# A change to a kernel

A Trainium2 kernel in Tile for eight cores. Each change is traced through the code before it is run; then its result is given, and at the end why.

## The inputs

From the reference program:

~~~python
kernel_name = 'mk_vit_tower_d1_tok_img768_r4_e5d518'
~~~

The reference program's inputs, by name, type and shape, before any split over the cores:

~~~text
x: bfloat16 [16, 2, 128, 128]
L0_tok_proj_w: bfloat16 [192, 512]
L0_tok_proj_b: bfloat16 [192]
L0_tok_pos_emb: bfloat16 [1, 64, 192]
L0_attn_in_proj_w: bfloat16 [768, 192]
L0_attn_conv_w: bfloat16 [384, 1, 4]
L0_attn_conv_b: bfloat16 [384]
L0_attn_x_proj_w: bfloat16 [80, 384]
L0_attn_dt_proj_w: bfloat16 [384, 48]
L0_attn_dt_proj_b: bfloat16 [384]
L0_attn_A_log: bfloat16 [384, 16]
L0_attn_D: bfloat16 [384]
L0_attn_out_proj_w: bfloat16 [192, 384]
L0_attn_alpha: bfloat16 [384]
L0_attn_feature_gating: bfloat16 [384]
L0_ffn_gate_w: bfloat16 [8, 192]
L0_ffn_w1: bfloat16 [8, 512, 192]
L0_ffn_w2: bfloat16 [8, 192, 512]
L0_ffn_w3: bfloat16 [8, 512, 192]
L0_ffn_ws1: bfloat16 [512, 192]
L0_ffn_ws2: bfloat16 [192, 512]
L0_ffn_ws3: bfloat16 [512, 192]
~~~

## The kernel

This version passes the check below.

~~~python
import concourse.bass as bass
import concourse.tile as tile
from concourse import mybir
from concourse.masks import make_identity
BF = mybir.dt.bfloat16
F32 = mybir.dt.float32
U32 = mybir.dt.uint32
ALU = mybir.AluOpType
AF = mybir.ActivationFunctionType
D = 192
I = 384
NS = 16
R = 48
T = 64
TOK = 128
HID = 512
E = 8
EPS = 1e-5
def input_shard_spec():
    return {"x": (("core_a", "core_b", "hbm"), None, None, None)}
def _windows(src2d, rows):
    return [src2d[0:rows, 0:128], src2d[0:rows, 64:192]]
def kernel(tc, ins, outs):
    nc = tc.nc
    x = ins["x"]
    proj_w, proj_b, pos = ins["L0_tok_proj_w"], ins["L0_tok_proj_b"], ins["L0_tok_pos_emb"]
    in_proj_w, conv_w, conv_b = ins["L0_attn_in_proj_w"], ins["L0_attn_conv_w"], ins["L0_attn_conv_b"]
    x_proj_w, dt_proj_w, dt_proj_b = ins["L0_attn_x_proj_w"], ins["L0_attn_dt_proj_w"], ins["L0_attn_dt_proj_b"]
    A_log, Dp, out_proj_w = ins["L0_attn_A_log"], ins["L0_attn_D"], ins["L0_attn_out_proj_w"]
    alpha, fg = ins["L0_attn_alpha"], ins["L0_attn_feature_gating"]
    gate_w = ins["L0_ffn_gate_w"]
    w1, w2, w3 = ins["L0_ffn_w1"], ins["L0_ffn_w2"], ins["L0_ffn_w3"]
    ws1, ws2, ws3 = ins["L0_ffn_ws1"], ins["L0_ffn_ws2"], ins["L0_ffn_ws3"]
    out = outs[0]
    with (
        tc.sbuf_pool(name="const", bufs=1) as cp,
        tc.sbuf_pool(name="work", bufs=1) as wp,
        tc.sbuf_pool(name="rot", bufs=3) as rp,
        tc.psum_pool(name="psA", bufs=6) as pq,
        tc.psum_pool(name="psB", bufs=2) as pgen,
        tc.manual_schedule(),
    ):
        def q(name, shape=(128, 512), dt=F32):
            return pq.tile(list(shape), dt, name=name, tag="q")
        def gen(name, shape, dt=F32):
            return pgen.tile(list(shape), dt, name=name, tag="gen")
        ident = cp.tile([128, 128], BF, name="ident")
        make_identity(nc, ident[:])
        def warm(n, t=None):
            t = q("warm") if t is None else t
            for _ in range(n):
                nc.tensor.matmul(t[:, 0:128], lhsT=ident[:], rhs=ident[:], start=True, stop=True)
        xs = wp.tile([64, 8, 8, 16], BF, name="xs")
        nc.sync.dma_start(out=xs[:].rearrange("r p w q -> r (p w q)"), in_=x[:, :, :, :].rearrange("b c h w -> (b c h w)").rearrange("(r f) -> r f", f=1024))
        nc.scalar.preload_act_table_set("natural_log_exp_and_others")
        cw_s = cp.tile([128, 3, 4], BF, name="cw_s")
        nc.scalar.dma_start(out=cw_s[:], in_=conv_w[:, 0, :].rearrange("(c p) k -> p c k", p=128))
        alog_s = cp.tile([128, 3, NS], BF, name="alog_s")
        nc.scalar.dma_start(out=alog_s[:], in_=A_log.rearrange("(c p) k -> p c k", p=128))
        posb = cp.tile([65, D], BF, name="posb")
        nc.gpsimd.dma_start(out=posb[0:64, :], in_=pos[0])
        nc.gpsimd.dma_start(out=posb[64:65, :], in_=proj_b[None, :])
        dtw_s = cp.tile([128, 3, R], BF, name="dtw_s")
        nc.gpsimd.dma_start(out=dtw_s[:], in_=dt_proj_w.rearrange("(c p) k -> p c k", p=128))
        xpn = cp.tile([R, I], BF, name="xpn")
        nc.gpsimd.dma_start(out=xpn[:], in_=x_proj_w[0:R, :])
        cb_s = cp.tile([128, 3], BF, name="cb_s")
        nc.gpsimd.dma_start(out=cb_s[:], in_=conv_b.rearrange("(c p) -> p c", p=128))
        gw_s = cp.tile([E, D], BF, name="gw_s")
        projT = cp.tile([128, 4, D], BF, name="projT")
        nc.sync.dma_start_transpose(out=projT[:], in_=proj_w[:, :])
        inT = cp.tile([128, 2, 2 * I], BF, name="inT")
        for j, win in enumerate(_windows(in_proj_w, 2 * I)):
            nc.sync.dma_start_transpose(out=inT[:, j:j + 1, :], in_=win)
        xpT = cp.tile([128, 3, R + 2 * NS], BF, name="xpT")
        nc.sync.dma_start_transpose(out=xpT[:], in_=x_proj_w[:, :])
        def chan(eng, src, name):
            t = cp.tile([128, 3], BF, name=name)
            eng.dma_start(out=t[:], in_=src.rearrange("(c p) -> p c", p=128))
            return t
        dtb_s = chan(nc.gpsimd, dt_proj_b[:], "dtb_s")
        al_s = chan(nc.sync, alpha[:], "al_s")
        d_s = chan(nc.sync, Dp[:], "d_s")
        fg_s = chan(nc.sync, fg[:], "fg_s")
        nc.sync.dma_start(out=gw_s[:], in_=gate_w[:, :])
        def load_pair(a_t, srcs):
            for j in range(2):
                nc.sync.dma_start_transpose(out=a_t[:, j:j + 1, :], in_=srcs[j])
        sT1 = cp.tile([128, 2, HID], BF, name="sT1")
        load_pair(sT1, _windows(ws1, HID))
        sT3 = cp.tile([128, 2, HID], BF, name="sT3")
        load_pair(sT3, _windows(ws3, HID))
        w1T, w3T, w2T = [], [], []
        w1f = w1.rearrange("e h d -> (e h) d")
        w3f = w3.rearrange("e h d -> (e h) d")
        w2f = w2.rearrange("e d h -> (e d) h")
        e0 = 0
        for g, G in enumerate((4, 2, 2)):
            t1 = cp.tile([128, 2, G * HID], BF, name=f"t1_{g}")
            t3 = cp.tile([128, 2, G * HID], BF, name=f"t3_{g}")
            t2 = cp.tile([128, 4, G * D], BF, name=f"t2_{g}")
            load_pair(t1, _windows(w1f[e0 * HID:(e0 + G) * HID], G * HID))
            load_pair(t3, _windows(w3f[e0 * HID:(e0 + G) * HID], G * HID))
            if g == 0:
                sT2 = cp.tile([128, 4, D], BF, name="sT2")
                nc.sync.dma_start_transpose(out=sT2[:], in_=ws2[:, :])
                outT = cp.tile([128, 3, D], BF, name="outT")
                nc.sync.dma_start_transpose(out=outT[:], in_=out_proj_w[:, :])
            nc.sync.dma_start_transpose(out=t2[:], in_=w2f[e0 * D:(e0 + G) * D])
            for i in range(G):
                w1T.append(t1[:, :, i * HID:(i + 1) * HID])
                w3T.append(t3[:, :, i * HID:(i + 1) * HID])
                w2T.append(t2[:, :, i * D:(i + 1) * D])
            e0 += G
        w1T.append(sT1[:]); w3T.append(sT3[:]); w2T.append(sT2[:])
        def diag(out, vals, m):
            nc.gpsimd.affine_select(out=out, in_=vals.unsqueeze(2).to_broadcast([128, m, 128]), compare_op=ALU.is_equal, fill=0.0, base=0,
                                    pattern=[[0, m], [-1, 128]], channel_multiplier=1)
        eps_t = cp.tile([128, 1], F32, name="eps_t")
        nc.vector.memset(eps_t[:], EPS)
        one_t = cp.tile([128, 1], F32, name="one_t")
        nc.vector.memset(one_t[:], 1.0)
        euler = cp.tile([128, E], F32, name="euler")
        nc.vector.memset(euler[:], 2.718281828459045)
        ones = cp.tile([128, 128], BF, name="ones")
        nc.vector.memset(ones[:], 1.0)
        sel = cp.tile([65, 128], BF, name="sel")
        nc.vector.memset(sel[:], 1.0)
        hidpad = wp.tile([128, 3, 2, T + 3], BF, name="hidpad")
        nc.vector.memset(hidpad[:, :, :, 0:3], 0.0)
        c_s = wp.tile([128, 128], BF, name="c_s")
        nc.vector.memset(c_s[:], 0.0)
        xTs = []
        for nm in "12":
            t = wp.tile([128, 2, 128], BF, name="xT" + nm)
            nc.vector.memset(t[0:64, 1, :], 0.0)
            xTs.append(t)
        dA_t = []
        for i in range(4):
            t = wp.tile([128, 8, T], F32, name=f"dA{i}")
            nc.vector.memset(t[:, :, 0:1], 0.0)
            dA_t.append(t)
        for b in range(2):
            nc.vector.tensor_copy(out=sel[0:64, :].rearrange("p (r b m) -> p r b m", r=2, b=2)[:, :, b, :], in_=ident[0:64, 0:64].rearrange("p (m r) -> p r m", r=2))
        pid = cp.tile([64, 2, 32], BF, name="pid")
        nc.vector.tensor_copy(out=pid[:], in_=ident[0:64, 0:64].rearrange("p (g h) -> p h g", h=2))
        csel = cp.tile([128, NS, 128], BF, name="csel")
        nc.vector.tensor_copy(out=csel[:], in_=ident[:, 64:64 + NS].unsqueeze(2).to_broadcast([128, NS, 128]))
        warm(20)
        PTps = [q(f"PTp{r}", [128, 2, 4, 32]) for r in range(2)]
        xr = wp.tile([64, 8, 8, 16], BF, name="xr")
        for a in range(2):
            nc.vector.tensor_copy(out=xr[:, 4 * a:4 * a + 4].rearrange("r w p q -> r p w q"), in_=xs[:, :, 4 * a:4 * a + 4, :])
            for r in range(2):
                for j in range(2):
                    nc.tensor.matmul(PTps[r][:, a, 2 * j:2 * j + 2, :], lhsT=xr[:, 4 * a + 2 * r + j].rearrange("r p q -> r (p q)"), rhs=pid[:], start=True, stop=True)
        PT = wp.tile([128, 4, 128], BF, name="PT")
        for r in range(2):
            (nc.vector.tensor_copy, nc.scalar.copy)[r](out=PT[:, :, r * 64:(r + 1) * 64].rearrange("f k (g a) -> f k g a", a=2), in_=PTps[r][:].rearrange("f a k g -> f k g a"))
        mps = [q("mp", [128, I]) for _ in range(3)]
        dwp = gen("dwp", [R, 3, 128], BF)
        h0p = gen("h0p", [128, D])
        def embed(p, stop):
            nc.tensor.matmul(p[:], lhsT=sel[:], rhs=posb[:], start=True, stop=False)
            for k in range(4):
                nc.tensor.matmul(p[:], lhsT=PT[:, k, :], rhs=projT[:, k, :], start=False, stop=(stop and k == 3))
        warm(4, h0p)
        embed(h0p, True)
        Aex = cp.tile([128, 2, NS], BF, name="Aex")
        nc.scalar.activation(out=Aex[:], in_=alog_s[:, 0:2, :], func=AF.Exp)
        Aex2 = cp.tile([128, NS], F32, name="Aex2")
        nc.scalar.activation(out=Aex2[:], in_=alog_s[:, 2, :], func=AF.Exp)
        warm(2, mps[0])
        for c in range(3):
            nc.tensor.transpose(dwp[:, c, :], dtw_s[:, c, :], ident[:])
        warm(9, mps[0])
        dwT = cp.tile([R, I], BF, name="dwT")
        Cwd = cp.tile([128, 12, 128], BF, name="Cwd")
        diag(Cwd[:], cw_s[:].rearrange("p c k -> p (c k)"), 12)
        Cbd = cp.tile([128, 3, 128], BF, name="Cbd")
        diag(Cbd[:], cb_s[:], 3)
        Adiag = cp.tile([128, 3, NS, 128], BF, name="Adiag")
        for c in range(2):
            diag(Adiag[:, c], Aex[:, c, :], NS)
        Mdt = cp.tile([128, 3, I], BF, name="Mdt")
        iota_i = cp.tile([128, E], mybir.dt.int32, name="iota_i")
        nc.gpsimd.iota(iota_i[:], pattern=[[1, E]], base=0, channel_multiplier=0)
        iota_f = cp.tile([128, E], F32, name="iota_f")
        nc.gpsimd.tensor_copy(out=iota_f[:], in_=iota_i[:])
        def layernorm(src, dst, nm, between=lambda: None):
            st = wp.tile([128, 6], F32, name="st" + nm)
            nc.vector.bn_stats(out=st[:], in_=src)
            hc = wp.tile([128, D], F32, name="h" + nm)
            nc.scalar.copy(out=hc[:], in_=src)
            mv = wp.tile([128, 2], F32, name="mv" + nm)
            nc.vector.bn_aggr(out=mv[:], in_=st[:])
            between()
            lv = wp.tile([128, 1], F32, name="lv" + nm)
            nc.scalar.activation(out=lv[:], in_=mv[:, 1:2], func=AF.Ln, bias=eps_t[:])
            rs = wp.tile([128, 1], F32, name="rs" + nm)
            nc.scalar.activation(out=rs[:], in_=lv[:], func=AF.Exp, scale=-0.5)
            nc.scalar.preload_act_table_set("silu_and_others")
            nc.vector.tensor_scalar(out=dst, in0=hc[:], scalar1=mv[:, 0:1], scalar2=rs[:], op0=ALU.subtract, op1=ALU.mult)
            return hc
        def transpose_x(xn, i):
            p = [(gen if i + j == 0 else q)(f"xTp{i}{j}", [128, 128], BF) for j in range(2)]
            nc.tensor.transpose(p[0][:], xn[:, 0:128], ident[:])
            nc.tensor.transpose(p[1][:], xn[:, 64:192], ident[:])
            s = xTs[i]
            nc.vector.tensor_copy(out=s[:, 0, :], in_=p[0][:])
            nc.vector.tensor_copy(out=s[64:128, 1, :], in_=p[1][64:128, :])
            return s
        xn = wp.tile([128, D], BF, name="xn")
        layernorm(h0p[:], xn[:], "1", lambda: nc.vector.tensor_copy(out=dwT[:], in_=dwp[:].rearrange("r c i -> r (c i)")))
        for c in range(3):
            nc.tensor.matmul(mps[c][:], lhsT=xpn[:, c * 128:(c + 1) * 128], rhs=dwT[:], start=True, stop=True)
            nc.scalar.copy(out=Mdt[:, c, :], in_=mps[c][:])
        xT = transpose_x(xn, 0)
        for c in range(3):
            hp = (gen if c == 2 else q)("hidp", [128, 128])
            for j in range(2):
                nc.tensor.matmul(hp[:], lhsT=inT[:, j, c * 128:(c + 1) * 128], rhs=xT[:, j, :], start=(j == 0), stop=(j == 1))
            nc.vector.tensor_copy(out=hidpad[:, c, :, 3:3 + T].rearrange("p b (m r) -> p r b m", r=2), in_=hp[:].rearrange("p (r b m) -> p r b m", r=2, b=2))
        gatep = gen("gatep", [128, 3, 128])
        for c in range(3):
            cc = 3 + c
            for j in range(2):
                nc.tensor.matmul(gatep[:, c, :], lhsT=inT[:, j, cc * 128:(cc + 1) * 128], rhs=xT[:, j, :], start=(j == 0), stop=(j == 1))
        sg = wp.tile([128, 3, 2, 2, T // 2], BF, name="sg")
        nc.scalar.activation(out=sg[:].rearrange("p c r b m -> p c (r b m)"), in_=gatep[:], func=AF.Silu)
        hB = wp.tile([128, 3, 128], BF, name="hB")
        for c in range(3):
            cvp = q("convp", [128, 2, T])
            for k in range(4):
                nc.tensor.matmul(cvp[:], lhsT=Cwd[:, c * 4 + k, :], rhs=hidpad[:, c, :, k:k + T], start=(k == 0), stop=False)
            nc.tensor.matmul(cvp[:], lhsT=Cbd[:, c, :], rhs=ones[:].rearrange("p (b t) -> p b t", b=2), start=False, stop=True)
            nc.scalar.activation(out=hB[:, c, :], in_=cvp[:].rearrange("p b t -> p (b t)"), func=AF.Silu)
        nc.scalar.preload_act_table_set("natural_log_exp_and_others")
        dtb_f = cp.tile([128, 3], F32, name="dtb_f")
        nc.vector.tensor_copy(out=dtb_f[:], in_=dtb_s[:])
        for n in range(NS):
            nc.vector.tensor_scalar(out=Adiag[:, 2, n, :], in0=ident[:], scalar1=Aex2[:, n:n + 1], scalar2=None, op0=ALU.mult)
        dt = wp.tile([128, 3, 2, T], BF, name="dt")
        u = wp.tile([128, 3, 128], BF, name="u")
        vm = wp.tile([128, 3, 128], F32, name="vm")
        ev = wp.tile([128, 3, 128], F32, name="ev")
        b_s = wp.tile([128, NS], F32, name="b_s")
        dtps = []
        for c in range(3):
            dp = q("dtp", [128, 128])
            for k in range(3):
                nc.tensor.matmul(dp[:], lhsT=Mdt[:, k, c * 128:(c + 1) * 128], rhs=hB[:, k, :], start=(k == 0), stop=(k == 2))
            dtps.append(dp)
            if c == 0:
                bp = gen("bp", [128, NS])
                for k in range(3):
                    nc.tensor.matmul(bp[:], lhsT=hB[:, k, :], rhs=xpT[:, k, R:R + NS], start=(k == 0), stop=(k == 2))
        cpp = gen("cpp", [R + 2 * NS, 128])
        for k in range(3):
            nc.tensor.matmul(cpp[:], lhsT=xpT[:, k, :], rhs=hB[:, k, :], start=(k == 0), stop=(k == 2))
        def sp_in(c):
            nc.vector.tensor_scalar(out=vm[:, c, :], in0=dtps[c][:], scalar1=dtb_f[:, c:c + 1], scalar2=20.0, op0=ALU.add, op1=ALU.min)
        def sp_act(cs):
            nc.scalar.activation(out=ev[:, cs, :], in_=vm[:, cs, :], func=AF.Exp)
            nc.scalar.activation(out=ev[:, cs, :], in_=ev[:, cs, :], func=AF.Ln, bias=one_t[:])
        def sp_dt(c):
            nc.vector.scalar_tensor_tensor(out=dt[:, c].rearrange("p b t -> p (b t)"), in0=dtps[c][:], scalar=dtb_f[:, c:c + 1], in1=ev[:, c, :], op0=ALU.add, op1=ALU.max)
        def sp_al(c):
            nc.vector.tensor_tensor(out=dt[:, c, :, T - 1], in0=dt[:, c, :, T - 1], in1=al_s[:, c:c + 1].to_broadcast([128, 2]), op=ALU.mult)
        def sp_u(c):
            nc.vector.tensor_tensor(out=u[:, c, :], in0=dt[:, c].rearrange("p b t -> p (b t)"), in1=hB[:, c, :], op=ALU.mult)
        uT = wp.tile([128, 3, 128], BF, name="uT")
        ups = {}
        def u_tr(c):
            ups[c] = q("up", [128, 128], BF)
            nc.tensor.transpose(ups[c][:], u[:, c, :], ident[:])
        def u_ev(c):
            (nc.vector.tensor_copy if c == 0 else nc.scalar.copy)(out=uT[:, c, :], in_=ups[c][:])
        Bd = wp.tile([128, NS, 128], BF, name="Bd")
        Dd = cp.tile([128, 3, 128], BF, name="Dd")
        Cb = wp.tile([128, NS, 128], BF, name="Cb")
        sgC = wp.tile([128, 4, 2, 64], BF, name="sgC")
        def emit_C(k):
            t = q("Cp", [128, 4, 128])
            for n in range(4):
                nc.tensor.matmul(t[:, n, :], lhsT=csel[:, k * 4 + n, :], rhs=c_s[:], start=True, stop=True)
            (nc.vector.tensor_copy if k == 3 else nc.scalar.copy)(out=Cb[:, k * 4:(k + 1) * 4, :], in_=t[:])
        yB = wp.tile([128, 3, 128], BF, name="yB")
        units = [(c, h) for c in range(3) for h in range(4)]
        dbs, prs, yps = {}, {}, {}
        def zmm(i):
            c, h = units[i]
            zt = q("zt")
            for n in range(4):
                nc.tensor.matmul(zt[:, n * 128:(n + 1) * 128], lhsT=Adiag[:, c, h * 4 + n, :],
                                 rhs=dt[:, c].rearrange("p b t -> p (b t)"), start=True, stop=True)
            dA = dA_t[i % 4]
            nc.scalar.activation(out=dA[:, :, 1:T], in_=zt[:].rearrange("p (m t) -> p m t", t=T)[:, :, 1:T], func=AF.Exp, scale=-1.0)
        def dbmm(i):
            c, h = units[i]
            db = q("db")
            nc.tensor.matmul(db[:], lhsT=uT[:, c, :], rhs=Bd[:, h * 4:h * 4 + 4, :].rearrange("p n t -> p (n t)"), start=True, stop=True)
            dbs[i] = db
        def scan(i, ns=slice(0, 4)):
            if i not in prs:
                prs[i] = (rp.tile([128, 4, 128], BF, name="S"), rp.tile([128, 4, 128], BF, name="pr"))
            S = prs[i][0][:, ns, :]
            nc.vector.tensor_tensor_scan(out=S.rearrange("p n t -> p (n t)"), data0=dA_t[i % 4][:].rearrange("p (n b) t -> p n b t", b=2)[:, ns].rearrange("p n b t -> p (n b t)"),
                                         data1=dbs[i][:].rearrange("p (n t) -> p n t", n=4)[:, ns, :].rearrange("p n t -> p (n t)"), initial=0.0, op0=ALU.mult, op1=ALU.add)
        def prod(i, ns=slice(0, 4), eng=nc.gpsimd):
            S, pr = prs[i]
            h = units[i][1]
            if i < 11:
                eng.tensor_tensor(out=pr[:, ns, :], in0=S[:, ns, :], in1=Cb[:, h * 4:h * 4 + 4, :][:, ns, :], op=ALU.mult)
            else:
                eng.tensor_tensor(out=pr[:, ns, :].rearrange("p n (r g) -> p n r g", r=2), in0=S[:, ns, :].rearrange("p n (g r) -> p n r g", r=2), in1=sgC[:, ns], op=ALU.mult)
        def ysum(i):
            c, h = units[i]
            if h == 0:
                yps[c] = gen("yp", [128, 128])
                nc.tensor.matmul(yps[c][:], lhsT=Dd[:, c, :], rhs=hB[:, c, :], start=True, stop=False)
            for n in range(4):
                nc.tensor.matmul(yps[c][:], lhsT=ident[:], rhs=prs[i][1][:, n, :], start=False, stop=(i in (3, 7, 10) and n == 3))
        def ygate(c):
            nc.vector.tensor_tensor(out=yB[:, c, :].rearrange("p (r b m) -> p r b m", r=2, b=2), in0=yps[c][:].rearrange("p (b m r) -> p r b m", b=2, r=2), in1=sg[:, c], op=ALU.mult)
        for c in range(3):
            sp_in(c)
            if c == 0:
                nc.vector.tensor_copy(out=b_s[:], in_=bp[:])
        nc.vector.tensor_copy(out=c_s[64:80, :], in_=cpp[64:80, :])
        warm(9)
        emit_C(3)
        warm(8)
        diag(Bd[:, 0:4], b_s[:, 0:4], 4)
        diag(Bd[:, 4:16], b_s[:, 4:16], 12)
        diag(Dd[:], d_s[:], 3)
        nc.gpsimd.tensor_tensor(out=sg[:, :, 1, :, T // 2 - 1], in0=sg[:, :, 1, :, T // 2 - 1], in1=fg_s[:].unsqueeze(2).to_broadcast([128, 3, 2]), op=ALU.mult)
        nc.gpsimd.tensor_tensor(out=sgC[:], in0=Cb[:, 12:16, :].rearrange("p n (g r) -> p n r g", r=2), in1=sg[:, 2].rearrange("p r b m -> p r (b m)").unsqueeze(1).to_broadcast([128, 4, 2, 64]), op=ALU.mult)
        sp_act(slice(0, 1))
        sp_act(slice(1, 3))
        sp_dt(0)
        sp_al(0)
        sp_u(0)
        zmm(0)
        u_tr(0)
        sp_dt(1)
        u_ev(0)
        dbmm(0)
        sp_al(1)
        sp_dt(2)
        sp_u(1)
        sp_al(2)
        sp_u(2)
        zmm(1)
        emit_C(0)
        scan(0)
        prod(0)
        dbmm(1)
        emit_C(1)
        scan(1)
        prod(1)
        zmm(2); dbmm(2)
        u_tr(1)
        u_tr(2)
        u_ev(1)
        u_ev(2)
        emit_C(2)
        zmm(3); dbmm(3)
        scan(2)
        prod(2)
        gwT = cp.tile([128, 2, E], BF, name="gwT")
        for i in range(3, 12):
            if i + 1 < 12:
                zmm(i + 1); dbmm(i + 1)
            ysum(i - 3)
            if i < 11:
                scan(i)
                prod(i, slice(0, 3 if i == 10 else 4))
            if i == 6:
                gwp = q("gwp", [128, 2, E], BF)
                nc.tensor.transpose(gwp[:, 0, :], gw_s[:, 0:128], ident[0:E, 0:E])
                nc.tensor.transpose(gwp[:, 1, :], gw_s[:, 64:192], ident[0:E, 0:E])
                nc.scalar.copy(out=gwT[:], in_=gwp[:])
            if i == 7:
                ygate(0)
            if i == 10:
                ygate(1)
        scan(11, slice(0, 2))
        prod(10, slice(3, 4), nc.vector)
        scan(11, slice(2, 4))
        for ns in (slice(0, 2), slice(2, 4)):
            prod(11, ns, nc.vector)
        ysum(9)
        op_ = gen("op_", [128, D])
        embed(op_, False)
        for c in range(2):
            nc.tensor.matmul(op_[:], lhsT=yB[:, c, :], rhs=outT[:, c, :], start=False, stop=False)
        warm(10)
        ysum(10)
        ygate(2)
        for n in range(4):
            nc.tensor.matmul(op_[:], lhsT=prs[11][1][:, n, :], rhs=outT[:, 2, :], start=False, stop=False)
        nc.tensor.matmul(op_[:], lhsT=yB[:, 2, :], rhs=outT[:, 2, :], start=False, stop=True)
        warm(18)
        xn2 = wp.tile([128, D], BF, name="xn2")
        h2 = layernorm(op_[:], xn2[:], "2")
        x2T = transpose_x(xn2, 1)
        lgp = gen("lgp", [128, E])
        for j in range(2):
            nc.tensor.matmul(lgp[:], lhsT=x2T[:, j, :], rhs=gwT[:, j, :], start=(j == 0), stop=(j == 1))
        lg = wp.tile([128, E], F32, name="lg")
        nc.vector.tensor_copy(out=lg[:], in_=lgp[:])
        m8 = wp.tile([128, 8], F32, name="m8")
        nc.vector.max(out=m8[:], in_=lg[:])
        ms = wp.tile([128, 8], F32, name="ms")
        nc.vector.tensor_scalar(out=ms[:], in0=m8[:], scalar1=m8[:, 0:1], scalar2=None, op0=ALU.subtract)
        e8 = wp.tile([128, 8], F32, name="e8")
        nc.gpsimd.tensor_tensor(out=e8[:], in0=euler[:], in1=ms[:], op=ALU.pow)
        ix = wp.tile([128, 8], U32, name="ix")
        nc.vector.max_index(out=ix[:], in_max=m8[:], in_values=lg[:])
        ixf = wp.tile([128, 2], F32, name="ixf")
        nc.vector.tensor_copy(out=ixf[:], in_=ix[:, 0:2])
        cwt = wp.tile([128, E], F32, name="cwt")
        zs = wp.tile([128, 1], F32, name="zs")
        s2 = wp.tile([128, 1], F32, name="s2")
        den = wp.tile([128, 1], F32, name="den")
        rec = wp.tile([128, 1], F32, name="rec")
        wt = wp.tile([128, 2], F32, name="wt")
        q0 = wp.tile([128, E], F32, name="q0")
        q1 = wp.tile([128, E], F32, name="q1")
        def gate1():
            nc.vector.reduce_sum(out=zs[:], in_=e8[:], axis=mybir.AxisListType.X)
            nc.vector.tensor_tensor(out=s2[:], in0=e8[:, 0:1], in1=e8[:, 1:2], op=ALU.add)
            nc.vector.scalar_tensor_tensor(out=den[:], in0=zs[:], scalar=1e-20, in1=s2[:], op0=ALU.mult, op1=ALU.add)
        def gate2():
            nc.vector.reciprocal(out=rec[:], in_=den[:])
        def gate3():
            nc.vector.tensor_scalar(out=wt[:], in0=e8[:, 0:2], scalar1=rec[:], scalar2=None, op0=ALU.mult)
            nc.vector.tensor_scalar(out=q0[:], in0=iota_f[:], scalar1=ixf[:, 0:1], scalar2=wt[:, 0:1], op0=ALU.is_equal, op1=ALU.mult)
            nc.vector.tensor_scalar(out=q1[:], in0=iota_f[:], scalar1=ixf[:, 1:2], scalar2=wt[:, 1:2], op0=ALU.is_equal, op1=ALU.mult)
            nc.vector.tensor_tensor(out=cwt[:], in0=q0[:], in1=q1[:], op=ALU.add)
        acc = wp.tile([128, D], F32, name="acc")
        mine = wp.tile([128, D], BF, name="mine")
        order = [8] + list(range(8))
        abs_, yp2s = {}, {}
        def up_mm(e, halves=(0,)):
            nh = 2 if e == 7 else 1
            w = HID // nh
            if halves[0] == 0:
                abs_[e] = []
            for k in halves:
                ab = [q(f"ab{a}") for a in range(2)]
                for a, wT in ((0, w1T[e]), (1, w3T[e])):
                    for m in range(w // 128):
                        ms_ = slice(k * w + m * 128, k * w + (m + 1) * 128)
                        for j in range(2):
                            nc.tensor.matmul(ab[a][:, m * 128:(m + 1) * 128], lhsT=wT[:, j, ms_], rhs=x2T[:, j, :], start=(j == 0), stop=(j == 1))
                abs_[e].append(ab)
        def act(e):
            hh = rp.tile([128, HID], BF, name="hh")
            sl = rp.tile([128, HID], BF, name="sl")
            w = HID // len(abs_[e])
            for k, ab in enumerate(abs_[e]):
                qs = slice(k * w, (k + 1) * w)
                nc.scalar.activation(out=sl[:, qs], in_=ab[0][:, 0:w], func=AF.Silu)
                nc.vector.tensor_tensor(out=hh[:, qs], in0=ab[1][:, 0:w], in1=sl[:, qs], op=ALU.mult)
            abs_[e] = hh
        def down_mm(e):
            hh = abs_[e]
            yp2 = q("yp3", [128, D]) if e == 7 else gen("yp2", [128, D])
            for m in range(4):
                nc.tensor.matmul(yp2[:], lhsT=hh[:, m * 128:(m + 1) * 128], rhs=w2T[e][:, m, :], start=(m == 0), stop=(m == 3))
            yp2s[e] = yp2
        def accum(e):
            if e == 8:
                nc.vector.tensor_tensor(out=acc[:], in0=yp2s[e][:], in1=h2[:], op=ALU.add)
                return
            dst = mine if e == 7 else acc
            nc.vector.scalar_tensor_tensor(out=dst[:], in0=yp2s[e][:], scalar=cwt[:, e:e + 1], in1=acc[:], op0=ALU.mult, op1=ALU.add)
        up_mm(8)
        act(8)
        up_mm(0)
        up_mm(1)
        down_mm(8)
        act(0)
        gate1()
        up_mm(2)
        down_mm(0)
        accum(8)
        gate2()
        act(1)
        gate3()
        accum(0)
        for e in range(1, 5):
            up_mm(e + 2)
            down_mm(e)
            act(e + 1)
            accum(e)
        up_mm(7, (0,))
        down_mm(5)
        up_mm(7, (1,))
        act(6)
        accum(5)
        act(7)
        down_mm(6)
        accum(6)
        down_mm(7)
        accum(7)
        every = wp.tile([64, 8, 2, D], BF, name="every")
        with tc.collective(replica_groups=[list(range(8))], shared_outs=[every[:]], sems=1) as cc:
            (recv,) = cc.sems
            inc = 0
            for r in range(2):
                inc += cc.remote_dma_broadcast_einops(every[:, :, r, :], mine[r * 64:(r + 1) * 64, :], remote_sem=recv, repeat="R p f -> S p R f")
            cc.wait_inc(recv, inc, acquire=[every[:]])
        of = out.rearrange("b (m r) d -> (b m) (r d)", r=2).rearrange("(k p) f -> p k f", p=64)
        nc.sync.dma_start(out=of, in_=every[:].rearrange("p k r d -> p k (r d)"))
~~~

## The check

Each version is built for the chip and then run in the instruction-level simulator with its race detector on. The run must end, and the outputs must be finite and agree with the reference within bounds. A version can fail by a data race, a semaphore race, a deadlock, NaN or inf, wrong values, a read of memory that it has not written, or a refusal by the build. The simulator fills memory that was never written with NaN and refuses most reads of bytes that still belong to an earlier tile. Tile gives a tile its slot at its first write; tiles of one tag take their slots in the order in which the code first writes them, while other ready work may be reordered; a deadlock over slots is found when the kernel is built. The race detector takes semaphore waits and drains, with what follows from them, as order. Queue order serves between TensorE's matmuls and transposes, except in the row-tile case below; on another engine it does not order a compute instruction's write after an earlier compute instruction's read, whatever the distance. It also counts as data races, when nothing orders them, two engines on one PSUM bank and 32-partition quadrant, reads included; two matmuls from different row tiles of one tiling mode into one bank and quadrant; and two Pool instructions in which different Q7 cores both read or both write the same 16 partitions, the cores being counted from each operand's start partition. A wait on an engine's compute instruction covers its earlier compute instructions. Most reads of SBUF or PSUM bytes last written under another tensor's name are refused, padding included.

## Change 1, to the kernel above

~~~diff
--- before.py
+++ after.py
@@ -64,21 +64,20 @@
         nc.gpsimd.dma_start(out=dtw_s[:], in_=dt_proj_w.rearrange("(c p) k -> p c k", p=128))
         xpn = cp.tile([R, I], BF, name="xpn")
         nc.gpsimd.dma_start(out=xpn[:], in_=x_proj_w[0:R, :])
-        cb_s = cp.tile([128, 3], BF, name="cb_s")
-        nc.gpsimd.dma_start(out=cb_s[:], in_=conv_b.rearrange("(c p) -> p c", p=128))
         gw_s = cp.tile([E, D], BF, name="gw_s")
         projT = cp.tile([128, 4, D], BF, name="projT")
         nc.sync.dma_start_transpose(out=projT[:], in_=proj_w[:, :])
         inT = cp.tile([128, 2, 2 * I], BF, name="inT")
         for j, win in enumerate(_windows(in_proj_w, 2 * I)):
             nc.sync.dma_start_transpose(out=inT[:, j:j + 1, :], in_=win)
-        xpT = cp.tile([128, 3, R + 2 * NS], BF, name="xpT")
-        nc.sync.dma_start_transpose(out=xpT[:], in_=x_proj_w[:, :])
         def chan(eng, src, name):
             t = cp.tile([128, 3], BF, name=name)
             eng.dma_start(out=t[:], in_=src.rearrange("(c p) -> p c", p=128))
             return t
-        dtb_s = chan(nc.gpsimd, dt_proj_b[:], "dtb_s")
+        cb_s = chan(nc.sync, conv_b[:], "cb_s")
+        dtb_s = chan(nc.sync, dt_proj_b[:], "dtb_s")
+        xpT = cp.tile([128, 3, R + 2 * NS], BF, name="xpT")
+        nc.sync.dma_start_transpose(out=xpT[:], in_=x_proj_w[:, :])
         al_s = chan(nc.sync, alpha[:], "al_s")
         d_s = chan(nc.sync, Dp[:], "d_s")
         fg_s = chan(nc.sync, fg[:], "fg_s")
@@ -166,10 +165,10 @@
                 nc.tensor.matmul(p[:], lhsT=PT[:, k, :], rhs=projT[:, k, :], start=False, stop=(stop and k == 3))
         warm(4, h0p)
         embed(h0p, True)
-        Aex = cp.tile([128, 2, NS], BF, name="Aex")
-        nc.scalar.activation(out=Aex[:], in_=alog_s[:, 0:2, :], func=AF.Exp)
-        Aex2 = cp.tile([128, NS], F32, name="Aex2")
-        nc.scalar.activation(out=Aex2[:], in_=alog_s[:, 2, :], func=AF.Exp)
+        Aex = cp.tile([128, 3, NS], BF, name="Aex")
+        nc.scalar.activation(out=Aex[:], in_=alog_s[:], func=AF.Exp)
+        Aex2 = cp.tile([128, NS // 2], F32, name="Aex2")
+        nc.scalar.activation(out=Aex2[:], in_=alog_s[:, 2, 0:NS // 2], func=AF.Exp)
         warm(2, mps[0])
         for c in range(3):
             nc.tensor.transpose(dwp[:, c, :], dtw_s[:, c, :], ident[:])
@@ -177,11 +176,12 @@
         dwT = cp.tile([R, I], BF, name="dwT")
         Cwd = cp.tile([128, 12, 128], BF, name="Cwd")
         diag(Cwd[:], cw_s[:].rearrange("p c k -> p (c k)"), 12)
+        Adiag = cp.tile([128, 3, NS, 128], BF, name="Adiag")
+        diag(Adiag[:, 0], Aex[:, 0, :], NS)
         Cbd = cp.tile([128, 3, 128], BF, name="Cbd")
         diag(Cbd[:], cb_s[:], 3)
-        Adiag = cp.tile([128, 3, NS, 128], BF, name="Adiag")
-        for c in range(2):
-            diag(Adiag[:, c], Aex[:, c, :], NS)
+        diag(Adiag[:, 1], Aex[:, 1, :], NS)
+        diag(Adiag[:, 2, NS // 2:], Aex[:, 2, NS // 2:], NS // 2)
         Mdt = cp.tile([128, 3, I], BF, name="Mdt")
         iota_i = cp.tile([128, E], mybir.dt.int32, name="iota_i")
         nc.gpsimd.iota(iota_i[:], pattern=[[1, E]], base=0, channel_multiplier=0)
@@ -238,7 +238,7 @@
         nc.scalar.preload_act_table_set("natural_log_exp_and_others")
         dtb_f = cp.tile([128, 3], F32, name="dtb_f")
         nc.vector.tensor_copy(out=dtb_f[:], in_=dtb_s[:])
-        for n in range(NS):
+        for n in range(NS // 2):
             nc.vector.tensor_scalar(out=Adiag[:, 2, n, :], in0=ident[:], scalar1=Aex2[:, n:n + 1], scalar2=None, op0=ALU.mult)
         dt = wp.tile([128, 3, 2, T], BF, name="dt")
         u = wp.tile([128, 3, 128], BF, name="u")
@@ -284,7 +284,7 @@
             t = q("Cp", [128, 4, 128])
             for n in range(4):
                 nc.tensor.matmul(t[:, n, :], lhsT=csel[:, k * 4 + n, :], rhs=c_s[:], start=True, stop=True)
-            (nc.vector.tensor_copy if k == 3 else nc.scalar.copy)(out=Cb[:, k * 4:(k + 1) * 4, :], in_=t[:])
+            nc.scalar.copy(out=Cb[:, k * 4:(k + 1) * 4, :], in_=t[:])
         yB = wp.tile([128, 3, 128], BF, name="yB")
         units = [(c, h) for c in range(3) for h in range(4)]
         dbs, prs, yps = {}, {}, {}
@@ -329,8 +329,6 @@
                 nc.vector.tensor_copy(out=b_s[:], in_=bp[:])
         nc.vector.tensor_copy(out=c_s[64:80, :], in_=cpp[64:80, :])
         warm(9)
-        emit_C(3)
-        warm(8)
         diag(Bd[:, 0:4], b_s[:, 0:4], 4)
         diag(Bd[:, 4:16], b_s[:, 4:16], 12)
         diag(Dd[:], d_s[:], 3)
@@ -338,6 +336,8 @@
         nc.gpsimd.tensor_tensor(out=sgC[:], in0=Cb[:, 12:16, :].rearrange("p n (g r) -> p n r g", r=2), in1=sg[:, 2].rearrange("p r b m -> p r (b m)").unsqueeze(1).to_broadcast([128, 4, 2, 64]), op=ALU.mult)
         sp_act(slice(0, 1))
         sp_act(slice(1, 3))
+        emit_C(3)
+        warm(8)
         sp_dt(0)
         sp_al(0)
         sp_u(0)
@@ -373,9 +373,11 @@
             if i + 1 < 12:
                 zmm(i + 1); dbmm(i + 1)
             ysum(i - 3)
+            if i >= 10:
+                warm(7)
             if i < 11:
                 scan(i)
-                prod(i, slice(0, 3 if i == 10 else 4))
+                prod(i)
             if i == 6:
                 gwp = q("gwp", [128, 2, E], BF)
                 nc.tensor.transpose(gwp[:, 0, :], gw_s[:, 0:128], ident[0:E, 0:E])
@@ -386,18 +388,18 @@
             if i == 10:
                 ygate(1)
         scan(11, slice(0, 2))
-        prod(10, slice(3, 4), nc.vector)
         scan(11, slice(2, 4))
-        for ns in (slice(0, 2), slice(2, 4)):
-            prod(11, ns, nc.vector)
+        prod(11, slice(0, 2))
+        prod(11, slice(2, 4), nc.vector)
         ysum(9)
         op_ = gen("op_", [128, D])
         embed(op_, False)
         for c in range(2):
             nc.tensor.matmul(op_[:], lhsT=yB[:, c, :], rhs=outT[:, c, :], start=False, stop=False)
-        warm(10)
+        warm(4)
         ysum(10)
         ygate(2)
+        warm(3)
         for n in range(4):
             nc.tensor.matmul(op_[:], lhsT=prs[11][1][:, n, :], rhs=outT[:, 2, :], start=False, stop=False)
         nc.tensor.matmul(op_[:], lhsT=yB[:, 2, :], rhs=outT[:, 2, :], start=False, stop=True)
~~~

### Trace

1. The diff, hunk by hunk.
 - Loads: `cb_s` and `dtb_s` move from the gpsimd queue to `chan(nc.sync, ...)`, and `xpT`'s transpose goes after them.
 - `Aex` grows from [128, 2, NS] to [128, 3, NS]; `Aex2` shrinks to [128, 8].
 - Pool `diag` calls: `Adiag` is allocated earlier, `diag(Adiag[:, 0])` comes before `Cbd`, and a call for `Adiag[:, 2, 8:]` is new.
 - The DVE loop over `Adiag[:, 2, n]` runs to 8 instead of 16.
 - `emit_C` always evacuates by `nc.scalar.copy`.
 - `emit_C(3); warm(8)` leaves the place after `warm(9)` and returns after `sp_act(slice(1, 3))`; tag "q", buffer `Cb[:, 12:16]`.
 - Tail loop: `warm(7)` for i of 10 and 11; `prod(i)` takes all four slices on Pool.
 - After the loop: `prod(11, slice(0, 2))` on Pool, the second half on DVE; warm counts change to 4 and 3.

2. Loads. `chan` makes [128, 3] BF tiles under the names "cb_s" and "dtb_s", and each is written by a plain DMA from the sync queue. `chan` is defined before its first use. `diag(Cbd[:], cb_s[:], 3)` and the `dtb_f` copy read them later in the code, so each has a producer. The Trainium skill's DMA page says a transpose next to ordinary DMAs needs nothing, and every transpose here still issues from sync. This closes.

3. `Aex`. Does every slice that is read get written? `nc.scalar.activation(out=Aex[:], in_=alog_s[:], func=AF.Exp)` has shape [128, 3, 16] on both sides. The calls read `Aex[:, 0, :]`, `Aex[:, 1, :]` and `Aex[:, 2, 8:]`, all inside it. `Aex2` is [128, 8] from `alog_s[:, 2, 0:8]`, and the loop reads `Aex2[:, n:n+1]` for n = 0 to 7. Closed by those ranges.

4. `Adiag[:, 2]`. DVE writes n = 0..7 and Pool writes `Adiag[:, 2, NS // 2:]`, which is n = 8..15; `diag`'s m is 8, matching pattern `[[0, 8], [-1, 128]]` and `vals` of [128, 8]. `zmm` for units 8 to 11 reads h*4+n from 0 to 15, so all sixteen are covered. The rounding of `Aex` to bf16 in the upper half adds nothing, since `Adiag` is bf16 and the diagonal is 1 times the value. SBUF growth is 32 bytes for `Aex` less 32 for `Aex2`. Closed.

5. `emit_C(3)` placement. The order after the change is:
 - `nc.vector.tensor_copy(out=c_s[64:80, :], in_=cpp[64:80, :])`
 - `warm(9)`
 - `diag(Bd[:, 0:4], ...)`, `diag(Bd[:, 4:16], ...)`, `diag(Dd[:], ...)`
 - the `sg` product with `fg_s`
 - `nc.gpsimd.tensor_tensor(out=sgC[:], in0=Cb[:, 12:16, :]..., ...)`
 - `sp_act(slice(0, 1))`, `sp_act(slice(1, 3))`
 - `emit_C(3)`, `warm(8)`.
 Who writes `Cb[:, 12:16]` before `sgC` is formed?

6. The writers of `Cb`. The only writing line is inside `emit_C(k)`: `nc.scalar.copy(out=Cb[:, k * 4:(k + 1) * 4, :], in_=t[:])`. For k = 3 it covers 12:16. The calls are `emit_C(3)` at its new place, then `emit_C(0)`, `emit_C(1)`, `emit_C(2)`, all later in the code. The line `Cb = wp.tile([128, NS, 128], BF, name="Cb")` only names the tile, and no memset touches it. So at the `sgC` line no byte of `Cb` has been written.

7. Could the schedule put the copy ahead of the read? Dependencies are drawn from each tile's access history in code order, so the later copy into 12:16 is a write after the Pool read and must wait for it. `tc.manual_schedule()` also stands over the whole block. The order is therefore read first, then write. The read is of 4 × 128 bf16 per partition, never written, in a pool with bufs=1; it reaches a tile that has had no first write, so not even a slot filled under its own name.

8. What would follow. The read meets unwritten bytes, which the simulator holds as NaN or still another tile's. `sgC` would carry them to `prod(11, ...)` through `in1=sgC[:, ns]`, then into `op_`. The read itself comes before any output.

9. Remaining places. `scan(10)` then `prod(10)` on Pool: `pr[:, 0:4]` is read by `ysum(10)` after it in code. In `prod(11)` the two halves write `pr[:, 0:2]` and `pr[:, 2:4]` and read `S` slices written by both `scan(11)` calls above them. The operands are SBUF bf16, legal on Pool. At i = 11, `zmm(12)` is excluded by `if i + 1 < 12`.

10. `warm(7)` takes one more "q" tile at i = 10 and at i = 11. Six slots exist. At i = 10, `zt` and `db` of unit 11 come first and then the warm tile; the older `db` tiles are released by scans already in the code, `scan(9)` being before it and `scan(10)` after it. At i = 11 `db` 11 is live while later tiles fit in the other slots. No cycle shows. The moved `emit_C(3)` takes one "q" slot after the three `dtp` tiles, whose last reader is `sp_dt(2)`: three held, plus "Cp", plus the warm tile, is five. `zt` makes six, and the next, `up`, reuses a slot whose user ends on TensorE or ACT work already issued. No wait runs in a circle there.

11. Weighing. The loads, the `Adiag` split and the tail are ordered and in range. The fault in steps 5 to 7 holds on every schedule: `sgC` reads `Cb[:, 12:16]` ahead of its only writer. It is met midway, before any NaN can reach the output, so the forecast is a refused read of unwritten memory. A NaN report is the less likely name for the same fault.

Verdict before the run: it reads memory that it has not written, or goes out of bounds (chance of passing: 2 in 100).

### Result

The version read memory that it had not written, or went out of bounds.

~~~text
concourse.bass_interp.WorkerFailure: Worker process crashed during simulation: 1 (exit code 1), 2 (exit code 1), 3 (exit code 1), 4 (exit code 1), 5 (exit code 1), 6 (exit code 1), 7 (exit code 1), 8 (exit code 1)
Worker 1 raised RuntimeError: Attempt to read data for sbuf tensor Cb_406 (id: 78) accessed memory that's uninitialized
(The other workers' errors are in this exception's `raised`, and on stderr.)
~~~

## Trying a fix

Steps 5 to 7 found it: the message's unwritten SBUF tensor `Cb_406` is `Cb`, read at 12:16 by the `sgC` product. A repair must put `emit_C(3)` before that read; moving the `sgC` line down keeps both `sp_act` calls ahead of the evacuation.

~~~diff
--- before.py
+++ after.py
@@ -334,8 +334,8 @@
         diag(Dd[:], d_s[:], 3)
         nc.gpsimd.tensor_tensor(out=sg[:, :, 1, :, T // 2 - 1], in0=sg[:, :, 1, :, T // 2 - 1], in1=fg_s[:].unsqueeze(2).to_broadcast([128, 3, 2]), op=ALU.mult)
-        nc.gpsimd.tensor_tensor(out=sgC[:], in0=Cb[:, 12:16, :].rearrange("p n (g r) -> p n r g", r=2), in1=sg[:, 2].rearrange("p r b m -> p r (b m)").unsqueeze(1).to_broadcast([128, 4, 2, 64]), op=ALU.mult)
         sp_act(slice(0, 1))
         sp_act(slice(1, 3))
         emit_C(3)
+        nc.gpsimd.tensor_tensor(out=sgC[:], in0=Cb[:, 12:16, :].rearrange("p n (g r) -> p n r g", r=2), in1=sg[:, 2].rearrange("p r b m -> p r (b m)").unsqueeze(1).to_broadcast([128, 4, 2, 64]), op=ALU.mult)
         warm(8)
         sp_dt(0)
~~~

The `sgC` product now follows the ACT copy into `Cb[:, 12:16]`, so Tile makes it wait for written bytes. No other Pool instruction stands between the two places, so Pool's order is unchanged, and no tile is added. The "q" slots keep the order of step 10. What remains is a fault that the early stop hid, perhaps in the tail where Pool and DVE share `prod(11)`; its slices are disjoint, which makes that unlikely. Chance of passing: 92 in 100.

The patched version passed the check.

The run confirms that `sgC` after `emit_C(3)` builds and passes with the rest of change 1; the patched version was not run on a chip, and no run tested the change's other hunks alone. The patch cures the fault. It gives up any overlap of the `sgC` product with the two `sp_act` calls. Putting `emit_C(3)` back above `sgC` would also supply the write, but undoes that move.

## Why change 1 failed

The deciding rule is that most reads, the Pool product's read of `Cb` among them, may not come before the first write of their bytes; it comes from the check's statement. Dependencies follow code order, so a copy placed later becomes a write after the read instead of its producer. In the original kernel `emit_C(3)` stood before `sgC`, which protected it.

A chip would be harmed too (not run): Pool would multiply leftover SBUF bytes into `sgC`, and the sums reach `op_`.

The trace in hindsight. Steps 5 to 7 decided it. The result settles step 11's doubt whether NaN would be reported first.

Step 10 says "`warm(7)` takes one more "q" tile at i = 10 and at i = 11", which is right, but its "three held, plus "Cp", plus the warm tile, is five" leaves the first warm out: `warm(9)` also takes a "q" tile, after the three `dtp` tiles and before "Cp". The true count of "q" tiles from the first `dtp` through the tile of `warm(8)` is six, so `zt` is the seventh. It is not the sixth, as that step has it, and needs a released slot. Candidates stand before it in code: the `warm(9)` tile has no reader, and the last reader of the first `dtp`, `sp_dt(0)`, precedes `zmm(0)`. The step's finding of no cycle stands, and the patched version, with the same sequence, built.

To carry over. When a change moves a block that fills a buffer later in the code, list every reader of that buffer between the old place and the new one. Under Tile a reader left above its only writer takes unwritten bytes, because code order sets the dependency.
